# A change to a kernel

A Trainium2 kernel in raw Bass. Each change is traced through the code before it is run; then its result is given, and at the end why.

## The inputs

From the reference program:

~~~python
kernel_name = 'mk_gnn_resnorm_d4_gnn_r32_0bece4'
~~~

The reference program's inputs, by name, type and shape:

~~~text
x: float32 [50000, 96]
src: int32 [50000]
dst: int32 [50000]
edge_attr_96: float32 [50000, 96]
edge_weight: float32 [50000]
L0_gnn_W1: float32 [96, 96]
L0_gnn_W1_loop: float32 [96, 96]
L0_gnn_b1: float32 [96]
L0_gnn_W2: float32 [96, 96]
L0_gnn_W2_loop: float32 [96, 96]
L0_gnn_b2: float32 [96]
L1_gnn_Wq: float32 [96, 96]
L1_gnn_bq: float32 [96]
L1_gnn_Wk: float32 [96, 96]
L1_gnn_bk: float32 [96]
L1_gnn_We: float32 [96, 96]
L1_gnn_be: float32 [96]
L1_gnn_Wv: float32 [96, 96]
L1_gnn_bv: float32 [96]
L2_gnn_W1: float32 [96, 96]
L2_gnn_b1: float32 [96]
L2_gnn_W2: float32 [96, 96]
L2_gnn_b2: float32 [96]
~~~

## The kernel

This version passes the check below. Parts that the changes do not touch are left out, as marked.

~~~python
import math
from contextlib import ExitStack
import concourse.bass as bass
from concourse import mybir
F32 = mybir.dt.float32
I32 = mybir.dt.int32
BF16 = mybir.dt.bfloat16
ALU = mybir.AluOpType
ACT = mybir.ActivationFunctionType
AX = mybir.AxisListType
P = 128
T = 4
GR = P * T
EPS = 1e-5
FAR = 1 << 20
PAD = 1 << 16
SRC, DST, WEIGHT, END_DST, START_DST, SLOT, FIRST, INV_DEG, IS_END, HALF_INV = range(10)
NF = 10
# ... lines 19 to 25 stand in the diff
    "C": dict(weighted=1, end_kept=1, scanned=1, src_turned=1, edge_turned=1, edge_cols=1, e_done=1, e_cols=1,
              conv_done=1, summed=1, half=1, y1=1, ln1_dve=7, ln1_act=3),
    "D": dict(src_turned=1, own_turned=1, src_cols=1, filled=1, k_done=1, q_done=1, v_done=1, score=2,
              sum_done=1, exped=1, clipped=1, msg=1, scanned=1, z_scanned=1, z_guarded=1, attn=2, y_turned=1,
# ... lines 30 to 46 stand in the diff
class Step:
    def __init__(self, g, s, h, groups):
        self.g, self.s, self.h, self.groups = g, s, h, groups
        self.s2 = s % 2
    def back(self, n):
        if isinstance(self.g, int) and self.g < n:
            return None
        s = (self.s - n) % DEPTH
        return Step(self.g - n, s, self.h + (self.s - n - s) // DEPTH, self.groups)
# ... lines 56 to 63 left out
    def of(self, st, part=None):
        return self.sem, self.base + self.per * st.g + (self.per if part is None else part)
class DmaSignal:
    def __init__(self, sems, bases, per):
        self.sems, self.bases, self.per = sems, bases, per
    def of(self, st):
        return self.sems[st.s], self.bases[st.s] + 16 * self.per * (st.h + 1)
def ticks(eng, groups, delay, body):
    warm = -(-(delay + DEPTH) // DEPTH)
    def tick(n, u, j):
        def at(k):
            s = (u - k) % DEPTH
            g = n - k
            if isinstance(g, int) and not 0 <= g < groups:
                return None
            return Step(g, s, j + (u - k - s) // DEPTH, groups)
        body(at)
    for n in range(DEPTH * warm):
        tick(n, n % DEPTH, n // DEPTH)
    rounds = (groups - 1) // DEPTH
    assert rounds > warm
    with eng.Fori(warm, rounds) as j:
        for u in range(DEPTH):
            tick(DEPTH * j + u, u, j)
    for n in range(DEPTH * rounds, groups + delay):
        tick(n, n % DEPTH, n // DEPTH)
def gnn_kernel(nc, a, out):
    N, D = a["x"].shape
    E = a["src"].shape[0]
    NG = -(-E // GR)
    NG += NG % 2
    EP = NG * GR
    C = EP // P
    NLAST = N - (NG - 1) * GR
    ROW = 2 * (2 + D)
    X_PART, OWN_PART = slice(2, 2 + D), slice(2 + D, 2 + 2 * D)
# ... lines 100 to 121 left out
    x1_t = dram("x1_t", (2 * EP, D))
    x2_t = dram("x2_t", (2 * EP, D))
    x3_t = dram("x3_t", (2 * EP, D))
    mean_t = dram("mean_t", (EP + 1, D))
    def groups(t):
        return t.rearrange("(g p t) d -> g p (t d)", p=P, t=T)
    nodes_in = a["x"][0:(NG - 1) * GR, :]
    nodes_out = out[0:(NG - 1) * GR, :]
    with ExitStack() as ctx:
        def sb(name, shape, dt=F32):
            return ctx.enter_context(nc.sbuf_tensor(name, shape, dt))
        def sem(name):
            return ctx.enter_context(nc.semaphore(name))
        deep_rows = [sb(f"deep_rows{i}", [P, DEPTH, T, D]) for i in range(4)]
# ... lines 136 to 138 left out
        row_tiles = [sb(f"rows{i}", [P, 2, T, D]) for i in range(7)]
# ... lines 140 to 158 left out
        psum = [ctx.enter_context(nc.psum_tensor(f"bank{i}", [P, GR], F32)) for i in range(8)]
# ... lines 160 to 220 left out
        def settle(eng):
            eng.sem_inc(s_settled, 1)
# ... lines 223 to 235 left out
        def flat(tile):
            return tile.rearrange("p t d -> p (t d)")
# ... lines 238 to 253 left out
        def ln_stats(dve, sg, n, st, y):
            for t in range(T):
                last = dve.bn_stats(ln_tiles[n - 1][0][:, st.s2, t, :], y[:, t, :])
            last.then_inc(sg[f"ln{n}_dve"].sem, 1)
        def ln_aggr(dve, sg, n, st):
            stats, mv, _ = ln_tiles[n - 1]
            d, ac = sg[f"ln{n}_dve"], sg[f"ln{n}_act"]
            dve.wait_ge(*d.of(st, 1))
            if old := st.back(2):
                dve.wait_ge(*ac.of(old))
            settle(dve)
            for t in range(T):
                last = dve.bn_aggr(mv[:, st.s2, t, :], stats[:, st.s2, t, :])
            last.then_inc(d.sem, 1)
        def ln_root(act, sg, n, st):
            _, mv, sc = ln_tiles[n - 1]
            d, ac = sg[f"ln{n}_dve"], sg[f"ln{n}_act"]
            act.wait_ge(*d.of(st, 2))
            act.activation(sc[:, st.s2, 1, :], mv[:, st.s2, :, 1], ACT.Ln, bias=eps_col[:, 0:1]).then_inc(ac.sem, 1)
            act.wait_ge(*ac.of(st, 1))
            act.activation(sc[:, st.s2, 2, :], sc[:, st.s2, 1, :], ACT.Exp, scale=-0.5).then_inc(ac.sem, 1)
        def ln_newton(dve, sg, n, st, i, mask=None):
            _, mv, sc = ln_tiles[n - 1]
            d, ac = sg[f"ln{n}_dve"], sg[f"ln{n}_act"]
            r0, t1, t2, r, nb = (sc[:, st.s2, k, :] for k in (2, 3, 4, 5, 6))
            if i == 0:
                dve.wait_ge(*ac.of(st, 2))
                dve.scalar_tensor_tensor(t1, mv[:, st.s2, :, 1], EPS, r0, ALU.add, ALU.mult).then_inc(d.sem, 1)
            elif i == 1:
                dve.wait_ge(*d.of(st, 3))
                dve.scalar_tensor_tensor(t2, t1, -0.5, r0, ALU.mult, ALU.mult).then_inc(d.sem, 1)
            elif i == 2:
                dve.wait_ge(*d.of(st, 4))
                dve.scalar_tensor_tensor(r, t2, 1.5, r0, ALU.add, ALU.mult).then_inc(d.sem, 1)
                if mask is not None:
                    dve.wait_ge(*d.of(st, 5))
                    dve.tensor_tensor(r, r, mask, ALU.mult).then_inc(d.sem, 1)
            elif ac.per == 3:
                dve.wait_ge(*d.of(st, d.per - 1))
                dve.scalar_tensor_tensor(nb, mv[:, st.s2, :, 0], -1.0, r, ALU.mult, ALU.mult).then_inc(d.sem, 1)
        def ln_apply_dve(dve, sg, n, st, y, result):
            _, mv, sc = ln_tiles[n - 1]
            dve.wait_ge(*sg[f"ln{n}_dve"].of(st, 5))
            settle(dve)
            for t in range(T):
                last = dve.tensor_scalar(result[:, t, :], y[:, t, :], mv[:, st.s2, t, 0:1],
                                         sc[:, st.s2, 5, t:t + 1], ALU.subtract, ALU.mult)
            last.then_inc(sg[f"ln{n}_dve"].sem, 1)
        def ln_apply_act(act, sg, n, st, y, result):
            _, _, sc = ln_tiles[n - 1]
            act.wait_ge(*sg[f"ln{n}_dve"].of(st))
            for t in range(T):
                last = act.activation(result[:, t, :], y[:, t, :], ACT.Identity,
                                      bias=sc[:, st.s2, 6, t:t + 1], scale=sc[:, st.s2, 5, t:t + 1])
            last.then_inc(sg[f"ln{n}_act"].sem, 1)
        @block.sync
        def _(sp):
# ... lines 311 to 365 left out
            def free(*signals_of_old):
                for sig, old in signals_of_old:
                    if old:
                        sp.wait_ge(*sig.of(old))
                        settle(sp)
            def load_meta(st, sig, g):
                sp.dma_start(meta[:, st.s, :, :], meta_g[g]).then_inc(sig.sems[st.s], 16)
            def load_flags(st, sig, table, g):
                sp.dma_start(flag[:, st.s, :], table[bass.ds(g * GR, GR)].unsqueeze(0).to_broadcast([D, GR]))\
                    .then_inc(sig.sems[st.s], 16)
            def save(st, sig, made, tile, table, g=None):
                sp.wait_ge(*made.of(st))
                settle(sp)
                sp.dma_start(groups(table)[st.g if g is None else g], tile).then_inc(sig.sems[st.s], 16)
            def load_rows(st, sig, tile, table, g):
                sp.dma_start(flat(tile[:, st.s]), groups(table)[g]).then_inc(sig.sems[st.s], 16)
            def load_source(st, sig, g):
                sp.dma_start(srcs[:, st.s, :, :], source_g[g]).then_inc(sig.sems[st.s], 16)
            def finish(sg, *names):
                for n in names:
                    for s in range(DEPTH):
                        sp.wait_ge(sg[n].sems[s], sg[n].bases[s] + 16 * sg[n].per * in_slot[s])
# ... lines 388 to 394 stand in the diff
                    load_meta(st, sg["meta_in"], st.g)
                if st := at(1):
                    old = st.back(DEPTH)
                    free((sg["node_stored"], old), (sg["y1"], old))
                    if isinstance(st.g, int) and st.g == NG - 1:
                        sp.dma_start(nodes[0:NLAST // T, st.s, :, X_PART],
                                     a["x"][(NG - 1) * GR:N, :].rearrange("(p t) d -> p t d", t=T))\
                            .then_inc(sg["x_in"].sems[st.s], 16)
                    else:
                        sp.dma_start(nodes[:, st.s, :, X_PART],
                                     nodes_in.rearrange("(g p t) d -> g p t d", p=P, t=T)[st.g])\
                            .then_inc(sg["x_in"].sems[st.s], 16)
                if st := at(3):
                    sp.wait_ge(*sg["own_part"].of(st))
                    settle(sp)
                    sp.dma_start(node_t[:, 2:ROW].rearrange("(g p t) d -> g p t d", p=P, t=T)[st.g],
                                 nodes[:, st.s, :, 2:ROW]).then_inc(sg["node_stored"].sems[st.s], 16)
# ... lines 412 to 424 stand in the diff
                    free((sb_["weighted"], old), (sb_["own_in"], old))
                    load_meta(st, sb_["meta_in"], st.g)
                if st := at(2):
# ... lines 428 to 435 stand in the diff
                    sp.dma_start(source_g[st.g], srcs[:, st.s, :, :]).then_inc(sb_["ids_stored"].sems[st.s], 16)
                    sp.wait_ge(*sb_["own_in"].of(st))
                    settle(sp)
                    sp.dma_start(x_own.rearrange("(g p t) d -> g p t d", p=P, t=T)[st.g],
# ... lines 440 to 460 stand in the diff
            def phase_c_from(edge_table):
                def phase_c(at):
                    if st := at(0):
                        free((sc["src_in"], st.back(DEPTH)))
                        load_source(st, sc["source_in"], st.g)
                    if st := at(2):
                        old = st.back(DEPTH)
                        free((sc["end_kept"], old))
                        load_meta(st, sc["meta_in"], st.g)
# ... lines 470 to 472 left out
                        elif isinstance(st.g, int) and st.g == NG - 1:
                            sp.dma_start(flat(ea[0:NLAST // T, st.s]),
                                         edge_table[(NG - 1) * GR:E, :].rearrange("(p t) d -> p (t d)", t=T))\
                                .then_inc(sc["edge_in"].sems[st.s], 16)
# ... lines 477 to 483 left out
                    if st := at(4):
                        sp.wait_ge(*sc["e_cols"].of(st))
                        settle(sp)
                        sp.dma_start(e_t[st.g], e_c[0:D, st.s2, :]).then_inc(sc["e_stored"].sems[st.s], 16)
# ... lines 488 to 499 left out
            def phase_d(at):
# ... lines 501 to 503 left out
                if st := at(2):
# ... lines 505 to 509 left out
                    sp.dma_start(e_c[0:D, st.s, :], e_t[g]).then_inc(sd["edge_in"].sems[st.s], 16)
# ... lines 511 to 516 left out
            def phase_e(at):
                if st := at(0):
                    free((se["src_in"], st.back(DEPTH)))
                    load_source(st, se["source_in"], NG - 1 - st.g)
                if st := at(2):
                    g = NG - 1 - st.g
                    old = st.back(DEPTH)
                    free((se["scanned"], old))
                    load_flags(st, se["meta_in"], flags_b, g)
                    free((se["y2"], old))
                    load_rows(st, se["x_in"], xo, x2_t, g)
# ... lines 528 to 533 stand in the diff
                    load_source(st, sf["source_in"], NG - 1 - st.g)
                if st := at(2):
                    g = NG - 1 - st.g
                    old = st.back(DEPTH)
# ... lines 538 to 545 stand in the diff
                if st := at(0):
                    free((sh["src_in"], st.back(DEPTH)))
                    load_source(st, sh["source_in"], NG - 1 - st.g)
                if st := at(2):
                    g = NG - 1 - st.g
                    old = st.back(DEPTH)
                    free((sh["scanned"], old))
                    load_flags(st, sh["meta_in"], flags_b, g)
# ... lines 554 to 560 left out
        def gather(pool, tile, table, index, sig, st):
            pool.indirect_dma_start(out=tile, out_offset=None, in_=table,
                                    in_offset=bass.IndirectOffsetOnAxis(ap=index, axis=0),
                                    bounds_check=table.shape[0] - 1, oob_is_err=False).then_inc(sig.sems[st.s], 16)
        def scatter(pool, table, index, tile, sig, st, scale=1):
            pool.indirect_dma_start(out=table, out_offset=bass.IndirectOffsetOnAxis(ap=index, axis=0), in_=tile,
                                    in_offset=None, bounds_check=scale * (N - 1), oob_is_err=False)\
                .then_inc(sig.sems[st.s], 16)
        @block.gpsimd
        def _(pool):
# ... lines 571 to 611 left out
            def phase_a(at):
# ... lines 613 to 621 left out
            def phase_b(at):
# ... lines 623 to 668 left out
            def results(s, at):
                if st := at(3):
                    pool.wait_ge(*s["ln1_act"].of(st))
# ... lines 672 to 682 left out
        def _(pe):
            pe.wait_ge(s_pads, 5)
            pe.wait_ge(s_prep, 5)
            pe.matmul(psum[0][:, 0:1], ones[:, :], small[:, 0:1], start=True, stop=True).then_inc(s_prep_pe, 1)
            pe.wait_ge(s_pool_const, 7)
            pe.wait_ge(s_prep, 16)
            pe.transpose(psum[1][0:1, 0:P], small[:, 2:3], ident[:, :]).then_inc(s_prep_pe, 1)
            pe.transpose(psum[2][0:1, 0:P], small[:, 3:4], ident[:, :]).then_inc(s_prep_pe, 1)
            pe.wait_ge(s_prep, 20)
            pe.matmul(psum[3][:, 0:1], row1[0:1, 2, :], ones[0:1, 0:1], start=True, stop=True).then_inc(s_prep_pe, 1)
            pe.matmul(psum[4][:, 0:1], row1[0:1, 3, :], ones[0:1, 0:1], start=True, stop=True).then_inc(s_prep_pe, 1)
            pe.wait_ge(s_weights, 16 * (len(w) + len(bias_of)))
            sg = signals("A")
            nodes = wide_rows
# ... lines 697 to 699 left out
            def phase_a(at):
# ... lines 701 to 706 left out
                if st := at(0):
                    pe.wait_ge(*sg["x_in"].of(st))
                    if old := st.back(2):
                        pe.wait_ge(*sg["x_cols"].of(old))
                    turn(pe, st.s2, nodes[:, st.s, :, X_PART]).then_inc(sg["x_turned"].sem, 1)
                if st := at(2):
                    pe.wait_ge(*sg["h_cols"].of(st))
                    if old := st.back(2):
                        pe.wait_ge(*sg["half"].of(old))
                    times(pe, 6 + st.s2, (h_c[:, st.s2], w["L0_gnn_W2_loop"][:, :]))\
                        .then_inc(sg["loop2_done"].sem, 1)
                if st := at(1):
                    pe.wait_ge(*sg["h_rows"].of(st))
                    if old := st.back(2):
                        pe.wait_ge(*sg["h_cols"].of(old))
# ... lines 722 to 729 stand in the diff
                if st := at(4):
                    pe.wait_ge(*sb_["h_cols"].of(st))
                    if old := st.back(1):
                        pe.wait_ge(*sb_["own_part"].of(old))
                    times(pe, 6, (h_c[:, st.s2], w["L0_gnn_W2_loop"][:, :])).then_inc(sb_["loop2_done"].sem, 1)
                if st := at(3):
                    pe.wait_ge(*sb_["conv_out"].of(st))
# ... lines 737 to 766 stand in the diff
            seg, ea_c, e_c = col_tiles[:3]
            pe.wait_ge(s_phase, 3)
            def phase_c(at):
                if st := at(2):
                    pe.wait_ge(*sc["scanned"].of(st))
                    if old := st.back(2):
                        pe.wait_ge(*sc["summed"].of(old))
                    times(pe, 6 + st.s2, (seg[0:D, st.s2], w["L0_gnn_W2"][:, :])).then_inc(sc["conv_done"].sem, 1)
                if st := at(1):
# ... lines 776 to 780 left out
                    if old := st.back(2):
                        pe.wait_ge(*sc["scanned"].of(old))
                    turn(pe, 2 + st.s2, xw[:, st.s2]).then_inc(sc["src_turned"].sem, 1)
# ... lines 784 to 794 left out
            def phase_d(at):
                if st := at(5):
# ... lines 797 to 804 left out
                    turn_back(pe, bank, y_c[0:D, st.s2]).then_inc(sd["y_turned"].sem, 1)
# ... lines 806 to 820 left out
                if st := at(0):
# ... lines 822 to 825 left out
                    pe.wait_ge(*sd["src_in"].of(st))
                    if old := st.back(1):
                        pe.wait_ge(*sd["src_cols"].of(old))
                    turn(pe, 0, xs[:, st.s]).then_inc(sd["src_turned"].sem, 1)
# ... lines 830 to 832 left out
            seg, rst, g_c = col_tiles[:3]
            pe.wait_ge(s_phase, 5)
            def phase_e(at):
                if st := at(2):
                    pe.wait_ge(*se["mlp_hidden"].of(st))
                    if old := st.back(2):
                        pe.wait_ge(*se["y2"].of(old))
                    times(pe, 6 + st.s2, (g_c[:, st.s2], w["L2_gnn_W2"][:, :])).then_inc(se["mlp2_done"].sem, 1)
                if st := at(0):
                    pe.wait_ge(*se["x_in"].of(st))
# ... lines 843 to 845 left out
                    pe.wait_ge(*se["src_in"].of(st))
                    turn(pe, st.s2, xs[:, st.s]).then_inc(se["src_turned"].sem, 1)
# ... lines 848 to 853 left out
            for phase, reader in (("F", "conv_out"), ("G", "y2")):
                s = signals(phase)
                xs, seg = deep_rows[0], col_tiles[0]
                pe.wait_ge(s_phase, PHASES.index(phase) + 1)
                def phase_fg(at):
                    if st := at(0):
                        pe.wait_ge(*s["src_in"].of(st))
                        if old := st.back(2):
                            pe.wait_ge(*s["scanned"].of(old))
                        turn(pe, st.s2, xs[:, st.s]).then_inc(s["src_turned"].sem, 1)
                    if st := at(1):
                        pe.wait_ge(*s["scanned"].of(st))
                        if old := st.back(2):
                            pe.wait_ge(*s[reader].of(old))
                        turn_back(pe, 2 + st.s2, seg[0:D, st.s2]).then_inc(s["y_turned"].sem, 1)
                ticks(pe, NG, 1, phase_fg)
        @block.scalar
        def _(act):
            act.preload_act_table_set("natural_log_exp_and_others")
            def store(st, sig, made, tile, table, g):
                act.wait_ge(*made.of(st))
# ... lines 875 to 881 stand in the diff
            def phase_a(at):
                if st := at(1):
                    act.wait_ge(*sg["loop1_done"].of(st))
                    act.activation(nodes[:, st.s, :, OWN_PART], rows_of(2 + st.s2), ACT.Copy)\
                        .then_inc(sg["own_part"].sem, 1)
                    if old := st.back(2):
                        act.wait_ge(*sg["h_turned"].of(old))
                        act.wait_ge(*sg["h_stored"].of(old))
                    act.activation(h[:, st.s2], rows_of(2 + st.s2), ACT.Relu).then_inc(sg["h_rows"].sem, 1)
                if st := at(0):
                    act.wait_ge(*sg["x_turned"].of(st))
                    if old := st.back(2):
                        act.wait_ge(*sg["loop1_done"].of(old))
                    act.activation(x_c[0:D, st.s2], psum[st.s2][0:D, :], ACT.Copy).then_inc(sg["x_cols"].sem, 1)
                if st := at(2):
                    act.wait_ge(*sg["loop2_done"].of(st))
                    if old := st.back(2):
# ... lines 899 to 921 stand in the diff
                if st := at(4):
                    act.wait_ge(*sb_["loop2_done"].of(st))
                    if old := st.back(2):
                        act.wait_ge(*sb_["own_part_stored"].of(old))
                    act.activation(own2[:, st.s2], rows_of(6), ACT.Copy).then_inc(sb_["own_part"].sem, 1)
                if st := at(3):
                    act.wait_ge(*sb_["h_turned"].of(st))
# ... lines 929 to 944 stand in the diff
                    if old := st.back(2):
# ... lines 946 to 964 stand in the diff
            act.wait_ge(s_phase, 3)
            def phase_c(at):
                if st := at(4):
                    if old := st.back(2):
                        act.wait_ge(*sc["x1_stored"].of(old))
                    ln_apply_act(act, sc, 1, st, y1[:, st.s2], x1[:, st.s2])
                if st := at(2):
                    act.wait_ge(*sc["summed"].of(st))
                    if old := st.back(2):
                        act.wait_ge(*sc["y1"].of(old))
                    act.activation(half[:, st.s2], hsum[:, st.s2], ACT.Relu, scale=0.5).then_inc(sc["half"].sem, 1)
# ... lines 976 to 991 left out
            x2, y_r = row_tiles[:2]
# ... lines 993 to 995 left out
            def phase_d(at):
                if st := at(8):
                    store(st, sd["x1_stored"], sd["ln1_act"], flat(x2[:, st.s2]), x2_t, NG - 1 - st.g)
                if st := at(3):
# ... lines 1000 to 1003 left out
                    act.activation(ex_c[0:D, st.s2], psum[5][0:D, :], ACT.Exp).then_inc(sd["exped"].sem, 1)
                if st := at(7):
                    if old := st.back(2):
                        act.wait_ge(*sd["x1_stored"].of(old))
# ... lines 1008 to 1016 left out
                if st := at(0):
                    act.wait_ge(*sd["src_turned"].of(st))
                    if old := st.back(DEPTH):
                        act.wait_ge(*sd["v_done"].of(old))
                    act.activation(xs_c[0:D, st.s], psum[0][0:D, :], ACT.Copy).then_inc(sd["src_cols"].sem, 1)
            ticks(act, NG, 8, phase_d)
            se = signals("E")
            y2, x3 = row_tiles[:2]
            seg, rst, g_c = col_tiles[:3]
            act.wait_ge(s_phase, 5)
            def phase_e(at):
                if st := at(5):
                    store(st, se["x1_stored"], se["ln1_act"], flat(x3[:, st.s2]), x3_t, NG - 1 - st.g)
                if st := at(4):
                    if old := st.back(2):
                        act.wait_ge(*se["x1_stored"].of(old))
                    ln_apply_act(act, se, 1, st, y2[:, st.s2], x3[:, st.s2])
                if st := at(3):
                    ln_root(act, se, 1, st)
                if st := at(1):
                    act.wait_ge(*se["mlp1_done"].of(st))
                    if old := st.back(2):
                        act.wait_ge(*se["mlp2_done"].of(old))
                    act.activation(g_c[0:D, st.s2], psum[4 + st.s2][0:D, :], ACT.Relu)\
# ... lines 1041 to 1047 stand in the diff
                    store(st, sf["x1_stored"], sf["conv_out"], flat(mean[:, st.s2]), mean_t[0:EP, :],
                          NG - 1 - st.g)
                if st := at(1):
                    act.wait_ge(*sf["y_turned"].of(st))
                    if old := st.back(2):
                        act.wait_ge(*sf["x1_stored"].of(old))
                    for t in range(T):
# ... lines 1055 to 1060 stand in the diff
            act.wait_ge(s_phase, 7)
            def phase_g(at):
                if st := at(2):
                    ln_root(act, sh, 1, st)
                    if old := st.back(2):
                        act.wait_ge(*sh["ids_out"].of(old))
                    ln_apply_act(act, sh, 1, st, y2[:, st.s2], res[:, st.s2])
            ticks(act, NG, 2, phase_g)
        @block.vector
        def _(dve):
# ... lines 1071 to 1180 left out
            def weigh(s, st, rows, result):
                dve.wait_ge(*s["src_in"].of(st))
                if old := st.back(2):
                    dve.wait_ge(*s["src_turned"].of(old))
                weight = f32(meta[:, st.s, :, WEIGHT:WEIGHT + 1]).to_broadcast([P, T, D])
                dve.tensor_tensor(result[:, st.s2], rows, weight, ALU.mult).then_inc(s["weighted"].sem, 1)
            def scan(s, st, name, result, slot, data, backward, used=None):
                order = backwards if backward else (lambda ap: ap)
                carry = 0 if backward else GR - 1
                initial = 0.0
                if old := st.back(1):
                    dve.wait_ge(*s[name].of(old))
                    initial = result[0:D, slot(old), carry:carry + 1]
                if used:
                    dve.wait_ge(*used)
                dve.tensor_tensor_scan(order(result[0:D, slot(st), :]), order(flag[:, st.s, :]), order(data),
                                       initial=initial, op0=ALU.mult, op1=ALU.add).then_inc(s[name].sem, 1)
            def s2(st):
                return st.s2
            def mix(s, st, own, half, y):
                dve.wait_ge(*s["half"].of(st))
                if old := st.back(2):
                    dve.wait_ge(*(s["ln1_dve"] if s["ln1_act"].per == 2 else s["ln1_act"]).of(old))
                dve.scalar_tensor_tensor(y[:, st.s2], own, 1.5, half[:, st.s2], ALU.mult, ALU.add)\
# ... lines 1205 to 1266 stand in the diff
                    dve.wait_ge(*sb_["flags_in"].of(st))
                    old = st.back(2)
                    scan(sb_, st, "scanned", seg, s2, psum[1][0:D, :], False, old and sb_["conv_done"].of(old))
                if st := at(0):
                    q = sb_["ids_made"]
                    dve.wait_ge(*sb_["meta_in"].of(st))
                    weigh(sb_, st, src_rows[:, st.s, :, X_PART], xw)
                    if old := st.back(DEPTH):
                        dve.wait_ge(*sb_["ids_stored"].of(old))
                    places = src_rows[:, st.s, :, 0:2].bitcast(I32)
# ... lines 1277 to 1283 stand in the diff
            dve.wait_ge(s_phase, 3)
            def phase_c(at):
                if st := at(3):
                    mix(sc, st, x[:, st.s], half, y1)
                if st := at(4):
                    for i in range(4):
                        ln_newton(dve, sc, 1, st, i, end_mask[:, st.s, :])
                if st := at(2):
                    dve.wait_ge(*sc["conv_done"].of(st))
                    dve.wait_ge(*sc["x_in"].of(st))
                    if old := st.back(2):
                        dve.wait_ge(*sc["half"].of(old))
                    dve.tensor_tensor(hsum[:, st.s2], rows_of(6 + st.s2), own2[:, st.s], ALU.add)\
                        .then_inc(sc["summed"].sem, 1)
                if st := at(3):
                    dve.wait_ge(*sc["y1"].of(st))
# ... lines 1300 to 1302 left out
                if st := at(1):
                    dve.wait_ge(*sc["src_turned"].of(st))
# ... lines 1305 to 1307 left out
                if st := at(0):
                    dve.wait_ge(*sc["meta_in"].of(st))
                    weigh(sc, st, hs[:, st.s], xw)
                    if old := st.back(DEPTH):
                        dve.wait_ge(*sc["ln1_dve"].of(old))
# ... lines 1313 to 1319 left out
            def phase_d(at):
                norm, last, sums, score, fill = at(7), at(6), at(3), at(2), at(1)
                if st := last:
                    q = sd["divided"]
                    bank = 6 + st.s2
                    dve.wait_ge(*sd["y_turned"].of(st))
# ... lines 1326 to 1328 left out
                if st := fill:
                    dve.wait_ge(*sd["meta_in"].of(st))
# ... lines 1331 to 1388 left out
            y2, x3 = row_tiles[:2]
            seg, rst, g_c = col_tiles[:3]
            dve.wait_ge(s_phase, 5)
            def phase_e(at):
                if st := at(3):
                    dve.wait_ge(*se["mlp2_done"].of(st))
                    if old := st.back(2):
                        dve.wait_ge(*se["ln1_act"].of(old))
                    dve.tensor_tensor(y2[:, st.s2], rows_of(6 + st.s2), xo[:, st.s], ALU.add)\
                        .then_inc(se["y2"].sem, 1)
# ... lines 1399 to 1401 left out
                if st := at(1):
                    dve.wait_ge(*se["meta_in"].of(st))
                    dve.wait_ge(*se["src_turned"].of(st))
# ... lines 1405 to 1409 left out
                if st := at(3):
                    dve.wait_ge(*se["y2"].of(st))
                    ln_stats(dve, se, 1, st, y2[:, st.s2])
                if st := at(1):
                    dve.wait_ge(*se["scanned"].of(st))
                    if old := st.back(2):
                        dve.wait_ge(*se["mlp1_done"].of(old))
                    dve.tensor_tensor(rst[0:D, st.s2], psum[2 + st.s2][0:D, :], seg[0:D, st.s2], ALU.add)\
                        .then_inc(se["rst"].sem, 1)
                if st := at(3):
                    ln_aggr(dve, se, 1, st)
            ticks(dve, NG, 4, phase_e)
# ... lines 1422 to 1433 stand in the diff
            dve.wait_ge(s_phase, 7)
            def phase_g(at):
                if st := at(2):
                    dve.wait_ge(*sh["y_turned"].of(st))
                    dve.wait_ge(*sh["index_in"].of(st))
                    if old := st.back(2):
                        dve.wait_ge(*sh["ln1_act"].of(old))
                    dve.wait_ge(*sh["x_in"].of(st))
                    dve.scalar_tensor_tensor(t1[:, st.s2], mo[:, st.s], 0.5, xo[:, st.s], ALU.mult, ALU.add)\
                        .then_inc(sh["y1"].sem, 1)
                    dve.wait_ge(*sh["y1"].of(st))
# ... lines 1445 to 1448 left out
                    last.then_inc(sh["y2"].sem, 1)
                    dve.wait_ge(*sh["y2"].of(st))
                    ln_stats(dve, sh, 1, st, y2[:, st.s2])
                    ln_aggr(dve, sh, 1, st)
                if st := at(0):
                    dve.wait_ge(*sh["meta_in"].of(st))
                    dve.wait_ge(*sh["src_turned"].of(st))
# ... lines 1456 to 1480 left out
~~~

## The check

Each version is built for the chip and then run in the instruction-level simulator with its race detector on. The run must end, and the outputs must be finite and agree with the reference within bounds. A version can fail by a data race, a semaphore race, a deadlock, NaN or inf, wrong values, a read of memory that it has not written, or a refusal by the build. The simulator fills memory that was never written with NaN and refuses most reads of bytes that still belong to an earlier tile. The race detector takes semaphore waits and drains, with what follows from them, as order. Queue order serves between TensorE's matmuls and transposes, except in the row-tile case below; on another engine it does not order a compute instruction's write after an earlier compute instruction's read, whatever the distance. It also counts as data races, when nothing orders them, two engines on one PSUM bank and 32-partition quadrant, reads included; two matmuls from different row tiles of one tiling mode into one bank and quadrant; and two Pool instructions in which different Q7 cores both read or both write the same 16 partitions, the cores being counted from each operand's start partition. A wait on an engine's compute instruction covers its earlier compute instructions. Most reads of SBUF or PSUM bytes last written under another tensor's name are refused, padding included.

## Change 1, to the kernel above

~~~diff
--- before.py
+++ after.py
@@ -19,7 +19,7 @@
 DEPTH = 4
 ENGINE_SIGNALS = {
     "A": dict(x_turned=1, x_cols=1, loop1_done=1, own_part=1, h_rows=1, h_turned=1, h_cols=1, loop2_done=1,
-              half=1, y1=1, ln1_dve=6, ln1_act=2, ln2_dve=6, ln2_act=3),
+              half=1, y1=1, ln1_dve=6, ln1_act=2),
     "B": dict(weighted=1, ids_made=2, scanned=1, src_turned=1, conv_done=1, summed=1, conv_out=1, h_turned=1,
               h_cols=1, loop2_done=1, own_part=1, x2_turned=1, x2_cols=1, mlp1_done=1, mlp_hidden=1,
               mlp2_done=1, y2=1, ln2_dve=6, ln2_act=3, ln1_dve=6, ln1_act=3),
@@ -30,17 +30,17 @@
               divided=3, ln1_dve=6, ln1_act=3),
     "E": dict(src_turned=1, own_turned=1, scanned=1, rst=1, mlp1_done=1, mlp_hidden=1, mlp2_done=1,
               y2=1, ln1_dve=6, ln1_act=3),
-    "F": dict(src_turned=1, scanned=1, y_turned=1, conv_out=1),
+    "F": dict(src_turned=1, scanned=1, y_turned=1, conv_out=1, ln1_dve=6, ln1_act=3),
     "G": dict(src_turned=1, scanned=1, y_turned=1, y1=1, y2=1, ln1_dve=6, ln1_act=3),
 }
 DMA_SIGNALS = {
-    "A": dict(meta_in=1, x_in=1, ids_out=4, node_stored=1, h_stored=1, x1_stored=1, x2_stored=1),
+    "A": dict(meta_in=1, x_in=1, ids_out=4, node_stored=1, h_stored=1, x1_stored=1),
     "B": dict(meta_in=1, flags_in=1, x_in=1, src_in=4, own_in=4, own_out=1, conv_stored=1, own_part_stored=1,
-              x2_stored=1, ids_stored=1, x1_stored=1),
+              x2_stored=1, x3_stored=1, ids_stored=1),
     "C": dict(source_in=1, meta_in=1, flags_in=1, x_in=2, edge_in=1, src_in=4, e_stored=1, x1_stored=1),
     "D": dict(source_in=1, meta_in=1, x_in=1, edge_in=1, src_in=4, x1_stored=1),
     "E": dict(source_in=1, meta_in=1, x_in=1, src_in=4, x1_stored=1),
-    "F": dict(source_in=1, meta_in=2, src_in=4, x1_stored=1),
+    "F": dict(source_in=1, meta_in=2, x_in=1, src_in=4, x1_stored=1, result_stored=1),
     "G": dict(source_in=1, meta_in=1, index_in=1, x_in=2, src_in=4, ids_out=4),
 }
 PHASES = "ABCDEFG"
@@ -388,7 +388,7 @@
                 sp.sem_inc(s_phase, 1)
             sg = signals("A")
             nodes = wide_rows
-            half, h, y1, x1, x2 = row_tiles[:5]
+            half, h, y1, x1 = row_tiles[:4]
             def phase_a(at):
                 if st := at(0):
                     free((sg["ids_out"], st.back(DEPTH)))
@@ -412,13 +412,11 @@
                     save(st, sg["h_stored"], sg["h_rows"], flat(h[:, st.s2]), h_t, NG + st.g)
                 if st := at(5):
                     save(st, sg["x1_stored"], sg["ln1_dve"], flat(x1[:, st.s2]), x1_t, NG + st.g)
-                if st := at(6):
-                    save(st, sg["x2_stored"], sg["ln2_act"], flat(x2[:, st.s2]), x2_t, NG + st.g)
-            ticks(sp, NG, 6, phase_a)
-            finish(sg, "node_stored", "h_stored", "x1_stored", "x2_stored", "ids_out")
+            ticks(sp, NG, 5, phase_a)
+            finish(sg, "node_stored", "h_stored", "x1_stored", "ids_out")
             sb_ = signals("B")
-            x2 = deep_rows[0]
-            xw, hsum, h, y2, x3, res, own2 = row_tiles
+            x1, x2 = deep_rows[:2]
+            xw, hsum, h, y2, x3, own2 = row_tiles[:6]
             def phase_b(at):
                 if st := at(0):
                     old = st.back(DEPTH)
@@ -428,8 +426,8 @@
                     old = st.back(DEPTH)
                     free((sb_["scanned"], old))
                     load_flags(st, sb_["flags_in"], flags_f, st.g)
-                    free((sb_["y2"], old))
-                    load_rows(st, sb_["x_in"], x2, x2_t, NG + st.g)
+                    free((sb_["ln1_act"], old))
+                    load_rows(st, sb_["x_in"], x1, x1_t, NG + st.g)
                 if st := at(3):
                     sp.wait_ge(*sb_["ids_made"].of(st))
                     settle(sp)
@@ -440,21 +438,13 @@
                                  wide_rows[:, st.s, :, X_PART]).then_inc(sb_["own_out"].sems[st.s], 16)
                 if st := at(4):
                     save(st, sb_["conv_stored"], sb_["conv_out"], flat(h[:, st.s2]), h_t)
-                if st := at(5):
-                    save(st, sb_["x2_stored"], sb_["ln2_act"], flat(x3[:, st.s2]), x3_t, NG + st.g)
+                    save(st, sb_["x2_stored"], sb_["ln1_act"], flat(x2[:, st.s]), x2_t, NG + st.g)
                 if st := at(6):
                     save(st, sb_["own_part_stored"], sb_["own_part"], flat(own2[:, st.s2]), own_part)
-                if st := at(7):
-                    sp.wait_ge(*sb_["ln1_act"].of(st))
-                    settle(sp)
-                    if isinstance(st.g, int) and st.g == NG - 1:
-                        sp.dma_start(out[(NG - 1) * GR:N, :].rearrange("(p t) d -> p (t d)", t=T),
-                                     flat(res[0:NLAST // T, st.s2])).then_inc(sb_["x1_stored"].sems[st.s], 16)
-                    else:
-                        sp.dma_start(groups(nodes_out)[st.g], flat(res[:, st.s2]))\
-                            .then_inc(sb_["x1_stored"].sems[st.s], 16)
-            ticks(sp, NG, 7, phase_b)
-            finish(sb_, "own_out", "conv_stored", "own_part_stored", "x2_stored", "ids_stored", "x1_stored")
+                if st := at(8):
+                    save(st, sb_["x3_stored"], sb_["ln2_act"], flat(x3[:, st.s2]), x3_t, NG + st.g)
+            ticks(sp, NG, 8, phase_b)
+            finish(sb_, "own_out", "conv_stored", "own_part_stored", "x2_stored", "x3_stored", "ids_stored")
             sc = signals("C")
             hs, own2, x, ea = deep_rows
             x1, e_c = row_tiles[4], col_tiles[2]
@@ -528,6 +518,7 @@
             ticks(sp, NG, 2, phase_e)
             finish(se, "x1_stored")
             sf = signals("F")
+            x3, res = deep_rows[1], row_tiles[1]
             def phase_f(at):
                 if st := at(0):
                     free((sf["src_in"], st.back(DEPTH)))
@@ -538,8 +529,19 @@
                     free((sf["scanned"], old), (sf["conv_out"], old))
                     load_flags(st, sf["meta_in"], flags_b, g)
                     load_meta(st, sf["meta_in"], g)
-            ticks(sp, NG, 2, phase_f)
-            finish(sf, "x1_stored")
+                    free((sf["ln1_act"], old))
+                    load_rows(st, sf["x_in"], x3, x3_t, NG + st.g)
+                if st := at(4):
+                    sp.wait_ge(*sf["ln1_act"].of(st))
+                    settle(sp)
+                    if isinstance(st.g, int) and st.g == NG - 1:
+                        sp.dma_start(out[(NG - 1) * GR:N, :].rearrange("(p t) d -> p (t d)", t=T),
+                                     flat(res[0:NLAST // T, st.s2])).then_inc(sf["result_stored"].sems[st.s], 16)
+                    else:
+                        sp.dma_start(groups(nodes_out)[st.g], flat(res[:, st.s2]))\
+                            .then_inc(sf["result_stored"].sems[st.s], 16)
+            ticks(sp, NG, 4, phase_f)
+            finish(sf, "x1_stored", "result_stored")
             sh = signals("G")
             xs, xo, mo = deep_rows[:3]
             def phase_g(at):
@@ -722,8 +724,8 @@
                     turn(pe, 4 + st.s2, h[:, st.s2]).then_inc(sg["h_turned"].sem, 1)
             ticks(pe, NG, 2, phase_a)
             sb_ = signals("B")
-            xw, hsum, h, y2, x3, res, own2 = row_tiles
-            x2 = deep_rows[0]
+            xw, hsum, h, y2, x3, own2 = row_tiles[:6]
+            x2 = deep_rows[1]
             seg, x2_c, g_c, h_c = col_tiles[:4]
             pe.wait_ge(s_phase, 2)
             def phase_b(at):
@@ -737,30 +739,32 @@
                     if old := st.back(1):
                         pe.wait_ge(*sb_["h_cols"].of(old))
                     turn(pe, 5, h[:, st.s2]).then_inc(sb_["h_turned"].sem, 1)
-                if st := at(2):
+                if st := at(5):
                     pe.wait_ge(*sb_["mlp_hidden"].of(st))
                     if old := st.back(1):
                         pe.wait_ge(*sb_["y2"].of(old))
                     times(pe, 4, (g_c[:, st.s2], w["L2_gnn_W2"][:, :])).then_inc(sb_["mlp2_done"].sem, 1)
+                if st := at(2):
                     pe.wait_ge(*sb_["scanned"].of(st))
                     if old := st.back(1):
                         pe.wait_ge(*sb_["summed"].of(old))
                     times(pe, 3, (seg[0:D, st.s2], w["L0_gnn_W1"][:, :])).then_inc(sb_["conv_done"].sem, 1)
-                if st := at(1):
+                if st := at(4):
                     pe.wait_ge(*sb_["x2_cols"].of(st))
                     if old := st.back(1):
                         pe.wait_ge(*sb_["mlp_hidden"].of(old))
                     times_cols(pe, 2, x2_c[:, st.s2], w["L2_gnn_W1"][:, :]).then_inc(sb_["mlp1_done"].sem, 1)
+                if st := at(1):
                     pe.wait_ge(*sb_["weighted"].of(st))
                     if old := st.back(1):
                         pe.wait_ge(*sb_["scanned"].of(old))
                     turn(pe, 1, xw[:, st.s2]).then_inc(sb_["src_turned"].sem, 1)
-                if st := at(0):
-                    pe.wait_ge(*sb_["x_in"].of(st))
+                if st := at(3):
+                    pe.wait_ge(*sb_["ln1_act"].of(st))
                     if old := st.back(1):
                         pe.wait_ge(*sb_["x2_cols"].of(old))
                     turn(pe, 0, x2[:, st.s]).then_inc(sb_["x2_turned"].sem, 1)
-            ticks(pe, NG, 4, phase_b)
+            ticks(pe, NG, 5, phase_b)
             sc = signals("C")
             ea = deep_rows[3]
             xw = row_tiles[0]
@@ -875,7 +879,7 @@
                 act.dma_start(groups(table)[g], tile).then_inc(sig.sems[st.s], 16)
             sg = signals("A")
             nodes = wide_rows
-            half, h, y1, x1, x2 = row_tiles[:5]
+            half, h, y1, x1 = row_tiles[:4]
             x_c, h_c = col_tiles[:2]
             act.wait_ge(s_phase, 1)
             act.wait_ge(s_pads, 5)
@@ -899,23 +903,18 @@
                         act.wait_ge(*sg["y1"].of(old))
                     act.activation(half[:, st.s2], rows_of(6 + st.s2), ACT.Relu, scale=0.5)\
                         .then_inc(sg["half"].sem, 1)
-                if st := at(4):
-                    if old := st.back(2):
-                        act.wait_ge(*sg["x2_stored"].of(old))
-                    ln_apply_act(act, sg, 2, st, x1[:, st.s2], x2[:, st.s2])
                 if st := at(1):
                     act.wait_ge(*sg["h_turned"].of(st))
                     if old := st.back(2):
                         act.wait_ge(*sg["loop2_done"].of(old))
                     act.activation(h_c[0:D, st.s2], psum[4 + st.s2][0:D, :], ACT.Copy)\
                         .then_inc(sg["h_cols"].sem, 1)
-                if st := at(3):
-                    ln_root(act, sg, 2, st)
                 if st := at(2):
                     ln_root(act, sg, 1, st)
-            ticks(act, NG, 4, phase_a)
+            ticks(act, NG, 2, phase_a)
             sb_ = signals("B")
-            xw, hsum, h, y2, x3, res, own2 = row_tiles
+            x1, x2 = deep_rows[:2]
+            xw, hsum, h, y2, x3, own2 = row_tiles[:6]
             seg, x2_c, g_c, h_c = col_tiles[:4]
             act.wait_ge(s_phase, 2)
             def phase_b(at):
@@ -929,16 +928,16 @@
                     if old := st.back(2):
                         act.wait_ge(*sb_["loop2_done"].of(old))
                     act.activation(h_c[0:D, st.s2], psum[5][0:D, :], ACT.Copy).then_inc(sb_["h_cols"].sem, 1)
-                if st := at(5):
-                    if old := st.back(2):
-                        act.wait_ge(*sb_["x1_stored"].of(old))
-                    ln_apply_act(act, sb_, 1, st, x3[:, st.s2], res[:, st.s2])
-                if st := at(3):
-                    if old := st.back(2):
-                        act.wait_ge(*sb_["ln1_act"].of(old))
+                if st := at(2):
+                    if old := st.back(DEPTH):
                         act.wait_ge(*sb_["x2_stored"].of(old))
+                        act.wait_ge(*sb_["y2"].of(old))
+                    ln_apply_act(act, sb_, 1, st, x1[:, st.s], x2[:, st.s])
+                if st := at(6):
+                    if old := st.back(2):
+                        act.wait_ge(*sb_["x3_stored"].of(old))
                     ln_apply_act(act, sb_, 2, st, y2[:, st.s2], x3[:, st.s2])
-                if st := at(4):
+                if st := at(1):
                     ln_root(act, sb_, 1, st)
                 if st := at(2):
                     act.wait_ge(*sb_["summed"].of(st))
@@ -946,19 +945,19 @@
                         act.wait_ge(*sb_["h_turned"].of(old))
                         act.wait_ge(*sb_["conv_stored"].of(old))
                     act.activation(h[:, st.s2], hsum[:, st.s2], ACT.Relu).then_inc(sb_["conv_out"].sem, 1)
-                if st := at(1):
+                if st := at(4):
                     act.wait_ge(*sb_["mlp1_done"].of(st))
                     if old := st.back(2):
                         act.wait_ge(*sb_["mlp2_done"].of(old))
                     act.activation(g_c[0:D, st.s2], psum[2][0:D, :], ACT.Relu).then_inc(sb_["mlp_hidden"].sem, 1)
-                if st := at(0):
+                if st := at(3):
                     act.wait_ge(*sb_["x2_turned"].of(st))
                     if old := st.back(2):
                         act.wait_ge(*sb_["mlp1_done"].of(old))
                     act.activation(x2_c[0:D, st.s2], psum[0][0:D, :], ACT.Copy).then_inc(sb_["x2_cols"].sem, 1)
-                if st := at(2):
+                if st := at(5):
                     ln_root(act, sb_, 2, st)
-            ticks(act, NG, 5, phase_b)
+            ticks(act, NG, 6, phase_b)
             sc = signals("C")
             xw, hsum, half, y1, x1 = row_tiles[:5]
             seg, ea_c, e_c = col_tiles[:3]
@@ -1041,7 +1040,8 @@
                         .then_inc(se["mlp_hidden"].sem, 1)
             ticks(act, NG, 5, phase_e)
             sf = signals("F")
-            mean = row_tiles[0]
+            mean, res = row_tiles[:2]
+            x3 = deep_rows[1]
             act.wait_ge(s_phase, 6)
             def phase_f(at):
                 if st := at(2):
@@ -1055,6 +1055,11 @@
                         last = act.activation(mean[:, st.s2, t, :], rows_of(2 + st.s2)[:, t, :], ACT.Copy,
                                               scale=f32(meta[:, st.s, t, INV_DEG:INV_DEG + 1]))
                     last.then_inc(sf["conv_out"].sem, 1)
+                    if old := st.back(2):
+                        act.wait_ge(*sf["result_stored"].of(old))
+                    ln_apply_act(act, sf, 1, st, x3[:, st.s], res[:, st.s2])
+                if st := at(0):
+                    ln_root(act, sf, 1, st)
             ticks(act, NG, 2, phase_f)
             sh = signals("G")
             t1, y2, res = row_tiles[:3]
@@ -1205,62 +1210,58 @@
                     .then_inc(s["y1"].sem, 1)
             sg = signals("A")
             nodes = wide_rows
-            half, h, y1, x1, x2 = row_tiles[:5]
+            half, h, y1, x1 = row_tiles[:4]
             dve.wait_ge(s_phase, 1)
             def phase_a(at):
-                for i in range(4):
-                    if st := at(4):
-                        ln_newton(dve, sg, 2, st, i)
-                    if st := at(3):
+                if st := at(3):
+                    ln_newton(dve, sg, 1, st, 0)
+                if st := at(2):
+                    mix(sg, st, nodes[:, st.s, :, X_PART], half, y1)
+                if st := at(3):
+                    for i in (1, 2):
                         ln_newton(dve, sg, 1, st, i)
-                if st := at(3):
-                    if old := st.back(2):
-                        dve.wait_ge(*sg["x1_stored"].of(old))
-                        dve.wait_ge(*sg["ln2_act"].of(old))
-                    ln_apply_dve(dve, sg, 1, st, y1[:, st.s2], x1[:, st.s2])
-                if st := at(2):
-                    mix(sg, st, nodes[:, st.s, :, X_PART], half, y1)
-                if st := at(3):
-                    dve.wait_ge(*sg["ln1_dve"].of(st))
-                    ln_stats(dve, sg, 2, st, x1[:, st.s2])
                 if st := at(2):
                     dve.wait_ge(*sg["y1"].of(st))
                     ln_stats(dve, sg, 1, st, y1[:, st.s2])
                 if st := at(3):
-                    ln_aggr(dve, sg, 2, st)
+                    if old := st.back(2):
+                        dve.wait_ge(*sg["x1_stored"].of(old))
+                    ln_apply_dve(dve, sg, 1, st, y1[:, st.s2], x1[:, st.s2])
                 if st := at(2):
                     ln_aggr(dve, sg, 1, st)
-            ticks(dve, NG, 4, phase_a)
+            ticks(dve, NG, 3, phase_a)
             sb_ = signals("B")
-            xw, hsum, h, y2, x3, res, own2 = row_tiles
-            x2 = deep_rows[0]
+            x1, x2 = deep_rows[:2]
+            xw, hsum, h, y2, x3, own2 = row_tiles[:6]
             seg = col_tiles[0]
             dve.wait_ge(s_phase, 2)
             def phase_b(at):
                 for i in range(4):
-                    if st := at(3):
+                    if st := at(2):
+                        ln_newton(dve, sb_, 1, st, i)
+                    if st := at(6):
                         ln_newton(dve, sb_, 2, st, i)
-                    if st := at(5):
-                        ln_newton(dve, sb_, 1, st, i)
-                if st := at(4):
-                    dve.wait_ge(*sb_["ln2_act"].of(st))
-                    ln_stats(dve, sb_, 1, st, x3[:, st.s2])
-                if st := at(2):
+                if st := at(1):
+                    dve.wait_ge(*sb_["x_in"].of(st))
+                    ln_stats(dve, sb_, 1, st, x1[:, st.s])
+                if st := at(5):
                     dve.wait_ge(*sb_["mlp2_done"].of(st))
                     if old := st.back(2):
                         dve.wait_ge(*sb_["ln2_act"].of(old))
                     dve.tensor_tensor(y2[:, st.s2], rows_of(4), x2[:, st.s], ALU.add).then_inc(sb_["y2"].sem, 1)
-                if st := at(4):
+                if st := at(1):
                     ln_aggr(dve, sb_, 1, st)
-                if st := at(2):
+                if st := at(5):
                     dve.wait_ge(*sb_["y2"].of(st))
                     ln_stats(dve, sb_, 2, st, y2[:, st.s2])
+                if st := at(2):
                     dve.wait_ge(*sb_["own_in"].of(st))
                     dve.wait_ge(*sb_["conv_done"].of(st))
                     if old := st.back(2):
                         dve.wait_ge(*sb_["conv_out"].of(old))
                     dve.tensor_tensor(hsum[:, st.s2], rows_of(3), wide_rows[:, st.s, :, OWN_PART], ALU.add)\
                         .then_inc(sb_["summed"].sem, 1)
+                if st := at(5):
                     ln_aggr(dve, sb_, 2, st)
                 if st := at(1):
                     dve.wait_ge(*sb_["src_turned"].of(st))
@@ -1277,7 +1278,7 @@
                     dve.tensor_copy(srcs[:, st.s, :, 0:2], places).then_inc(q.sem, 1)
                     dve.tensor_scalar(srcs[:, st.s, :, 2:4], places[:, :, 1:2].to_broadcast([P, T, 2]),
                                       float(EP), None, ALU.min).then_inc(q.sem, 1)
-            ticks(dve, NG, 5, phase_b)
+            ticks(dve, NG, 6, phase_b)
             sc = signals("C")
             hs, own2, x, ea = deep_rows
             xw, hsum, half, y1, x1 = row_tiles[:5]
@@ -1422,12 +1423,18 @@
             sf = signals("F")
             dve.wait_ge(s_phase, 6)
             def phase_f(at):
-                st = at(0)
-                dve.wait_ge(*sf["meta_in"].of(st))
-                dve.wait_ge(*sf["src_turned"].of(st))
-                old = st.back(2)
-                scan(sf, st, "scanned", seg, s2, psum[st.s2][0:D, :], True, old and sf["y_turned"].of(old))
-            ticks(dve, NG, 0, phase_f)
+                if st := at(1):
+                    for i in range(4):
+                        ln_newton(dve, sf, 1, st, i)
+                if st := at(0):
+                    dve.wait_ge(*sf["meta_in"].of(st))
+                    dve.wait_ge(*sf["src_turned"].of(st))
+                    old = st.back(2)
+                    scan(sf, st, "scanned", seg, s2, psum[st.s2][0:D, :], True, old and sf["y_turned"].of(old))
+                    dve.wait_ge(*sf["x_in"].of(st))
+                    ln_stats(dve, sf, 1, st, deep_rows[1][:, st.s])
+                    ln_aggr(dve, sf, 1, st)
+            ticks(dve, NG, 1, phase_f)
             sh = signals("G")
             xs, xo, mo = deep_rows[:3]
             t1, y2, res = row_tiles[:3]
~~~

### Trace

1. Hunks in order.
   - Signal tables: A loses `ln2_dve`, `ln2_act`, `x2_stored`. B swaps `x1_stored` for `x3_stored`. F gains `ln1_dve=6, ln1_act=3`, `x_in`, `result_stored`.
   - SP: A drops the x2 save and runs to delay 5. B loads `x1` (deep_rows[0]) from x1_t, saves `x2` (deep_rows[1]) at(4) and x3 at(8). F loads x3 into deep_rows[1] and stores `res` (row_tiles[1]) to `out`.
   - PE: B's turn of x2, mlp1 and mlp2 move to delays 3, 4, 5, with banks 0, 2, 4 kept.
   - ACT: A loses the ln2 work. B applies ln1 at(2) and ln2 at(6), with roots at(1) and at(5). F gains a root at(0) and an apply at(1).
   - DVE: A's order is rewritten. B runs ln1 stats at(1) and newton at(2), ln2 stats at(5) and newton at(6). F gains stats, aggr and newton.

2. A signal resolves as `self.base + self.per * st.g + part`, so it is one running count. All six `ln1_dve` increments of step g must come before the first one of step g+1. In A with base b, step g owns b+6g+1 (stats), +2 (aggr), +3, +4, +5 (newton 0, 1, 2) and +6 (`ln_apply_dve`). Does the new DVE order in A keep this?

3. DVE by hand in A.
   - Tick 2: mix(0), then stats(0) brings b+1, then aggr(0) waits b+1 and brings b+2.
   - Tick 3: newton 0 of step 0 waits `ln1_act` part 2 and brings b+3. mix(1) follows. `for i in (1, 2)` brings b+4 and b+5. Then `ln_stats(dve, sg, 1, st, y1[:, st.s2])` for step 1 ends with an increment, giving b+6. Only then does `ln_apply_dve(dve, sg, 1, st, y1[:, st.s2], x1[:, st.s2])` run for step 0. It waits `of(st, 5)` = b+5, already met, and its own increment gives b+7. aggr(1) waits `of(1, 1)` = b+7 and gives b+8.
   So stats(1) supplies the value that stands for "apply(0) finished". The counts match again after apply, and no wait hangs. The old order placed the apply of at(3) ahead of the stats of at(2).

4. A middle trip, tick n: the count enters at b+6(n-3)+2. Newton takes it to +5, stats(n-2) to +6, apply(n-3) to +7. The swap repeats on every step but the last. At tick NG+2 no at(2) exists, so only apply(NG-1) gives its +6, which is right.

5. Who uses the full value `ln1_dve.of(st)`? SP does: `save(st, sg["x1_stored"], sg["ln1_dve"], flat(x1[:, st.s2]), x1_t, NG + st.g)`. `save` runs `sp.wait_ge(*made.of(st))`, which for step 0 is b+6, then starts a DMA reading x1 slot 0. That wait is met by the completion of stats(1). The four `tensor_scalar` writes of x1 slot 0 are issued after it, and a wait on an instruction covers earlier ones only.

6. Could another SP wait cover apply(g) before the save at tick g+5? In that tick SP takes `y1` of g (through free at at(1)), `own_part` of g+2, and `h_rows` of g+1. ACT makes `own_part`(g+2) at its tick g+3, first in the body. The last LN root that ACT has run by then is `ln_root` of step g, at tick g+2, and it needs only b+6g+2. The root of g+1 needs b+6g+8, which would cover apply(g), but it stands at the end of ACT's tick g+3, after `own_part`. `y1`(g) precedes apply too. The free on `ids_out` of g+1 is fed by Pool lines 613 to 621, which are left out. The printed Pool signal for A is a scatter of node ids, and no printed line ties it to x1. `settle(sp)` only increments `s_settled`; it waits for nothing on DVE. So nothing printed orders the DMA's read after the apply.

7. Is it a semaphore race instead? All increments of `ln1_dve` come from DVE in queue order, and the Trainium skill's PSUM page describes the VectorE queue as strict FIFO. The increment reaching b+6 is always that of stats(1). The wait is deterministic but names the wrong instruction, so the conflict is over the bytes of x1.

8. Other consumers in A. mix(m) waits `ln1_dve` of m-2 before rewriting y1, also one instruction short. For step 2 in tick 4, though, newton 0 of step 1 stands before it and waits `ln1_act` part 2, which follows ACT's wait on b+8. That covers apply(0), so y1 is safe.

9. B's counts. ln1: newton 0 to 3 of at(2) brings +3 to +6 before stats at(1), then aggr. ln2: newton at(6) precedes stats and aggr at(5). Both stay in step order. Slot of x2: ACT waits `x2_stored` and `y2` of step g-4 before rewriting. `y2` follows mlp2, mlp1, x2_cols and PE's turn, so every reader is covered.

10. B for deadlock. ACT tick m, at(6), waits `x3_stored` of m-8, issued in SP tick m. SP's earlier waits there are `ln1_act` of m-4 and `own_part` of m-6, both from ACT tick m-2. DVE's y2 of m-5 waits `ln2_act` of m-7, ACT tick m-1. No cycle appears.

11. F: newton of at(1) comes before stats of at(0), so its counts hold. SP reloads deep_rows[1] after `ln1_act` of g-4, which follows DVE's full count and thus its stats read. `res` slots wait on `result_stored` of g-2, which SP issues one tick later without needing that ACT step. `finish(sf, "x1_stored", "result_stored")` closes `out` before G. x3_t rows NG+g are finished in B through `x3_stored`.

12. Weighing: B and F close on their waits. In A, SP's save of x1 can start before or during the apply that produces it, on every step but the last. The order is missing on every schedule, and it lies in the first phase. Stale or partly written x1 in x1_t would follow only as a consequence. The forecast is a data race on x1 between DVE's apply and SP's DMA read.

Verdict before the run: it fails with a data race (chance of passing: 4 in 100).

### Result

The version failed with a data race.

~~~text
RaceCondition: Single-core race (core 0)
READ(rows3) without proper synchronization with prior op WRITE(rows3) which is DVE instruction #81, but this READ is only synchronized with DVE instructions through #80. The current op is SDMA packets on HWDGE queue of SP (qSPDynamicHW) engines 0,1,2,3,4,5,6,7,8,9,10,11,12,13,14,15 (#50 on engine 0).
Prior Instruction I-12528 : DVE TensorScalarPtr out=[dt.float32@rows3_set:[[768, 128], [1, 96]]] in=[dt.float32@rows2_set:[[768, 128], [1, 96]], dt.float32@ln_mv0_set:[[16, 128], [1, 1]], dt.float32@ln_s0_set+20:[[56, 128], [1, 1]]] op0=AluOpType.subtract reverse0=False op1=AluOpType.mult reverse1=False apply_transpose=False is_tensor_scalar_addr=False is_scalar_tensor_tensor=False is_tensor_tensor_scan=False negate_second_output=False 
Current Instruction I-214 :  SP DMACopy out=[dt.float32@x1_t_set+4816896:[[384, 128], [1, 384]]] in=[dt.float32@rows3_set:[[768, 128], [1, 384]]] queue=qSPDynamicHW mode=Copy oob_is_err=True cce_op=AluOpType.bypass single_packet=False ant_dge_precooked=True  update:S[x1_stored0]+=16
~~~

## Trying a fix

Steps 3 to 5 found this fault. `rows3` is `x1`; DVE #81 is the `t` = 0 write of `ln_apply_dve`; I-214 is SP's `x1_stored` save, ordered only through #80. The apply must make its step's sixth `ln1_dve` increment before the next stats.

~~~diff
--- before.py
+++ after.py
@@ -1221,12 +1221,11 @@
                     for i in (1, 2):
                         ln_newton(dve, sg, 1, st, i)
+                if st := at(3):
+                    if old := st.back(2):
+                        dve.wait_ge(*sg["x1_stored"].of(old))
+                    ln_apply_dve(dve, sg, 1, st, y1[:, st.s2], x1[:, st.s2])
                 if st := at(2):
                     dve.wait_ge(*sg["y1"].of(st))
                     ln_stats(dve, sg, 1, st, y1[:, st.s2])
-                if st := at(3):
-                    if old := st.back(2):
-                        dve.wait_ge(*sg["x1_stored"].of(old))
-                    ln_apply_dve(dve, sg, 1, st, y1[:, st.s2], x1[:, st.s2])
-                if st := at(2):
                     ln_aggr(dve, sg, 1, st)
             ticks(dve, NG, 3, phase_a)
~~~

Each tick in A now counts newton to b+5, apply to b+6, then the next step's stats and aggr. SP's wait for b+6 therefore covers all four writes of x1. The wait on `x1_stored` of two steps earlier needs only SP's same tick, so no cycle appears. B and F already place the older step first. The main risk is a fault in B or F that the early stop hid. Chance of passing: 87 in 100.

The patched version passed the check.

The pass confirms that the moved stats were the whole fault that the check could find. It is a cure: the same instructions run, with no wait added and each step's sixth increment back on its apply. Nothing of the change's set of goals is given up beyond the new order of those two blocks in A. The feared hidden fault in B or F did not appear. The patched version was not run on a chip.

## Why change 1 failed

The deciding rule is in the code: `of` returns a running total, which names an instruction only while increments come in step order. Before the change, A's DVE body placed the apply of at(3) ahead of the stats of at(2), and that placing made SP's wait for the sixth value cover the writes of x1. On a chip nothing orders the DMA read after the write either, so stale x1 may be stored. Whether timing would hide that was not run.

The trace in hindsight. The forecast was right, with the right cause. Step 3 decided it by counting b+5, b+6, b+7; step 5 tied b+6 to SP's read of x1 slot 0.

Step 6 has a false item: "`h_rows` of g+1". By the line count of the hunk header, the `h_stored` save stands in the `at(3)` block, so SP's tick g+5 waits for `h_rows` of g+2. ACT makes it at tick g+3, still before the root of g+1 that waits for b+6g+8, so the conclusion stands.

Step 6 also calls the Pool signal "a scatter of node ids". Only `ids_out=4` is printed for it in A; the Pool body is left out. The message settles that doubt for step 0. Step 10's list of SP's earlier waits in tick m is incomplete: the printed lines also wait there, among others, for `ids_made` of m-3 and, in the `at(4)` block, for `conv_out` of m-4, which ACT makes at tick m-2. They come from earlier ticks, so its conclusion stands. Steps 9 to 11, which found B and F sound, agree with the pass of the patched version.

To carry over. When a change reorders pipeline stages on an engine whose steps share one running semaphore count, list the increments in issue order over two adjacent steps. Check for each value that a consumer waits for that the instruction which raises it is the one the consumer needs or, where both are compute instructions, a later one on that engine, or that another chain of waits gives the order.
